# A change to a kernel

A Trainium2 kernel in raw Bass. Each change is traced through the code before it is run; then its result is given, and at the end why.

## The inputs

From the reference program:

~~~python
kernel_name = 'mk_flamingo_gated_d1_seqx_r8_7cd998'
~~~

The reference program's inputs, by name, type and shape:

~~~text
x: float32 [32, 56, 128]
ctx_1024: float32 [32, 1500, 128]
g_xattn: float32 [1]
g_ffn: float32 [1]
L0_xattn_qkv_w: float32 [384, 128]
L0_xattn_qkv_b: float32 [384]
L0_xattn_sa_out_w: float32 [128, 128]
L0_xattn_sa_out_b: float32 [128]
L0_xattn_in_proj_w: float32 [384, 128]
L0_xattn_in_proj_b: float32 [384]
L0_xattn_mha_out_w: float32 [128, 128]
L0_xattn_mha_out_b: float32 [128]
L0_xattn_lin1_w: float32 [512, 128]
L0_xattn_lin1_b: float32 [512]
L0_xattn_lin2_w: float32 [128, 512]
L0_xattn_lin2_b: float32 [128]
L0_xattn_ln1_g: float32 [128]
L0_xattn_ln1_b: float32 [128]
L0_xattn_ln2_g: float32 [128]
L0_xattn_ln2_b: float32 [128]
L0_xattn_ln3_g: float32 [128]
L0_xattn_ln3_b: float32 [128]
L0_ffn_router_w: float32 [4, 128, 4]
L0_ffn_router_b: float32 [4, 4]
L0_ffn_ln_g: float32 [4, 4, 128]
L0_ffn_ln_b: float32 [4, 4, 128]
L0_ffn_w1: float32 [4, 4, 128, 512]
L0_ffn_b1: float32 [4, 4, 512]
L0_ffn_w2: float32 [4, 4, 512, 128]
L0_ffn_b2: float32 [4, 4, 128]
~~~

## The kernel

This version passes the check below. Parts that the changes do not touch are left out, as marked.

~~~python
import concourse.bass as bass
from concourse import mybir
from contextlib import ExitStack
B, NQ, NKEY, C = 32, 56, 1500, 128
HEADS, HD = 8, 16
FF = 512
LAYERS, EXPERTS = 4, 4
TOK = B * NQ
P = 128
TP = PAIR = 2 * NQ
TILES = TOK // TP
KT, KP = 12, 125
QW = HEADS * NQ
STRIPS, SR = 4, 32
GROUPS, GT = 3, 4
KW = NKEY // GROUPS
CB = 8
CW = CB * NQ
CHUNKS = TOK // CW
CT = CW // TP
FT = FF // P
MS = 64.0
SQUARES = 9
COLUMNS = 10 + FT + LAYERS * EXPERTS
ROWS = 3 * P + LAYERS * EXPERTS + 2
EPS = 1e-5
WS = 64.0
def flamingo_block(nc, x, ctx_t, squares, columns, rows, dense, moe_columns, w1, w2, b2, out):
    f32, f16 = mybir.dt.float32, mybir.dt.float16
    ALU, ACT, AX = mybir.AluOpType, mybir.ActivationFunctionType, mybir.AxisListType
    add, sub, mul = ALU.add, ALU.subtract, ALU.mult
    es = ExitStack()
    with es:
        def sb(name, shape, dt=f32):
            return es.enter_context(nc.sbuf_tensor(name, shape, dt))
        def sem(name):
            return es.enter_context(nc.semaphore(name))
        ident = sb("ident", [P, P])
        ident_ms = sb("ident_ms", [P, P], f16)
        ones32 = sb("ones32", [P, P])
        scale_h = sb("scale_h", [P, P], f16)
        ones_w = sb("ones_w", [P, P], f16)
        ones_h = ones_w[:, 0:TP]
        neghalf = sb("neghalf", [P, CT])
# ... lines 45 to 73 left out
        at = [0]
        def early(words, dt=f32):
            v = q_region[:, at[0]:at[0] + words]
            at[0] += words
            return v if dt is f32 else v.bitcast(dt)
        k32 = [early(NKEY + 4) for i in range(2)]
        k16 = [early((NKEY + 4) // 2, f16) for i in range(2)]
        v_own = [early(KT * P).rearrange("p (t c) -> p t c", t=KT) for i in range(2)]
        probs = [early(GT * QW).rearrange("p (s n) -> p s n", s=STRIPS) for i in range(2)]
        t32 = [sb(f"t32_{i}", [P, NKEY]) for i in range(2)]
        qo = sb("qo", [P, B, PAIR])
        q16 = [sb(f"q16_{i}", [P, PAIR], f16) for i in range(2)]
        q32 = [sb(f"q32_{i}", [P, PAIR]) for i in range(2)]
        part_max = sb("part_max", [P, STRIPS, GROUPS])
        neg_max = sb("neg_max", [P, STRIPS])
        max_diag = sb("max_diag", [P, STRIPS, PAIR], f16)
        shift16 = [sb(f"shift16_{i}", [P, PAIR], f16) for i in range(2)]
        o_raw = sb("o_raw", [P, 2 * PAIR])
        inverse = sb("inverse", [P, PAIR])
        w1_raw = sb("w1_raw", [P, EXPERTS, FF])
        w2_raw = sb("w2_raw", [P, EXPERTS * FT, P])
        def region(chunk, words, dt=f32, at=0):
            v = q_region[:, chunk * CB * QW + at:chunk * CB * QW + at + words]
            return v if dt is f32 else v.bitcast(dt)
        EW, HW = EXPERTS * FF // 2, FT * CW
# ... lines 99 to 122 left out
        psum = es.enter_context(nc.psum_tensor("psum", [P, 8, 512], f32))
        bank = [psum[:, i, :] for i in range(8)]
# ... lines 125 to 128 left out
        consts_made, pool_step = sem("consts_made"), sem("pool_step")
# ... lines 130 to 132 left out
        y_tr, y_tr_evac, sa_mm, sa_added, z_tr, z_tr_evac = (sem(n) for n in ("y_tr", "y_tr_evac", "sa_mm", "sa_added", "z_tr", "z_tr_evac"))
        q_mm, q_done, q16_done, q32_done = sem("q_mm"), sem("q_done"), sem("q16_done"), sem("q32_done")
        k_mm, k_done, k16_done, v_mm, v_done = (sem(n) for n in ("k_mm", "k_done", "k16_done", "v_mm", "v_done"))
        max_mm, max_read, neg_ready, diag_ready, shift_mm, shift_ready = (
            sem(n) for n in ("max_mm", "max_read", "neg_ready", "diag_ready", "shift_mm", "shift_ready"))
        score_mm, prob_done, pv_mm, o_copied = (sem(n) for n in ("score_mm", "prob_done", "pv_mm", "o_copied"))
        inv_ready, ctx_done = sem("inv_ready"), sem("ctx_done")
        x_biased = sem("x_biased")
        ca_mm, ca_added, ca_back, x2_tr, x2_tr_evac = (sem(n) for n in ("ca_mm", "ca_added", "ca_back", "x2_tr", "x2_tr_evac"))
        ff_back = sem("ff_back")
# ... lines 143 to 153 left out
        LN_IN, LN_ONE, LN_TWO, LN_THREE, LN_OUTER = range(5)
        LN_SLOT = (0, 1, 0, 1, 2)
        BR = 32
        def chunk(c):
            return slice(CT * c, CT * (c + 1)) if is_int(c) else bass.ds(c * CT, CT)
        def tiles_of(bank_i):
            return bank[bank_i][0:TP, :].rearrange("p (t c) -> p t c", t=CT)
        def units_before(l, g, e):
            return g * EXPERTS + (CHUNKS * EXPERTS * l + e)
        def expert_groups(engine, body):
            for l in range(LAYERS):
                peeled = 2 if l == LAYERS - 1 else 1
                for g in range(peeled):
                    body(l, g)
                with engine.Fori(peeled, CHUNKS) as g:
                    body(l, g)
        def chained(engine, s, base):
            done = [0]
            def link(ins):
                done[0] += 1
                ins.then_inc(s, 1)
                engine.wait_ge(s, base + done[0])
            return link
        def router_terms(m):
            slot = m % 2 if is_int(m) and m < CHUNKS else 0
            return e_stds[0:TP, slot, :], lg_biases[0:TP, slot, :, :]
        def follower(l, g):
            if is_int(g, 0):
                return CHUNKS * l + CHUNKS - 1, l, CHUNKS - 1
            if l == LAYERS - 1:
                return None
            return g + (CHUNKS * (l + 1) - 1), l + 1, g - 1
        block = es.enter_context(nc.Block())
        def seq_pairs(engine, step):
            step(0, 0)
            step(1, 1)
            with engine.Fori(1, B // 2 - 1) as i:
                for par in range(2):
                    step(i * 2 + par, par)
            step(B - 2, 0)
            step(B - 1, 1)
        def is_int(b, v=None):
            return type(b) is int and (v is None or b == v)
        def one(v, b):
            return v[:, b, :] if is_int(b) else v[:, bass.ds(b, 1), :].rearrange("p o w -> p (o w)")
        K_BANKS, V_BANKS, SHIFT_BANK = (6, 7, 6), (6, 7, 5), 5
        M_BANKS = (5, 6, 7, 5, 6, 7, 5, 6, 5, 6, 7, 5)
        MAXES = STRIPS * GROUPS
        @block.sync
        def _(sp):
            x_v = x.rearrange("(t p) c -> p t c", p=TP)
            for c in range(CHUNKS):
                sp.dma_start(x_tm[0:TP, chunk(c), :], x_v[:, chunk(c), :]).then_inc(x_loaded[c], 16)
            for b in range(2):
                sp.dma_start(t32[b][:], ctx_t[b]).then_inc(t_loaded[b], 16)
            sp.dma_start(dense_s[:], dense).then_inc(w_loaded, 16)
            sp.dma_start(moe_columns_s[:], moe_columns).then_inc(moe_loaded, 16)
            sp.dma_start(w1_raw[:], w1[0]).then_inc(w1_loaded, 16)
            sp.dma_start(w2_raw[:], w2[0]).then_inc(w2_loaded, 16)
            for l in range(LAYERS):
                sp.wait_ge(b2_cleared, l + 1)
                for row in (0, BR):
                    sp.dma_start(b2_raw[l][row:row + 1, :], b2[l:l + 1, :]).then_inc(b2_loaded, 16)
            def load_t(b, par):
                if not is_int(b) or b >= 2:
                    sp.wait_ge(v_mm, (b - 1) * GROUPS)
                sp.dma_start(t32[par][:], ctx_t[b] if is_int(b) else ctx_t[bass.ds(b, 1), :, :].rearrange("o p n -> (o p) n")).then_inc(t_loaded[par], 16)
            with sp.Fori(1, B // 2) as i:
                for par in range(2):
                    load_t(i * 2 + par, par)
            for l in range(1, LAYERS):
                sp.wait_ge(w_split, 2 * EXPERTS * l - EXPERTS)
                sp.dma_start(w1_raw[:], w1[l]).then_inc(w1_loaded, 16)
                sp.wait_ge(w_split, 2 * EXPERTS * l)
                sp.dma_start(w2_raw[:], w2[l]).then_inc(w2_loaded, 16)
            out_v = out.rearrange("(t p) c -> p t c", p=TP)
            for g in range(CHUNKS):
                sp.wait_ge(out_ready, g + 1)
                sp.dma_start(out_v[:, chunk(g), :], x_tm[0:TP, chunk(g), :]).then_inc(out_stored, 16)
            sp.wait_ge(out_stored, 16 * CHUNKS)
        @block.gpsimd
        def _(pool):
            steps = [0]
            def step(ins):
                steps[0] += 1
                ins.then_inc(pool_step, 1)
                pool.wait_ge(pool_step, steps[0])
            step(nc.gpsimd.memset(ident[:], 0.0))
            step(nc.gpsimd.affine_select(out=ident[:], in_=ident[:], compare_op=ALU.not_equal, fill=1.0, base=0,
                                         pattern=[[-1, P]], channel_multiplier=1))
            nc.gpsimd.tensor_scalar(ident_ms[:], ident[:], 1.0 / MS, None, mul).then_inc(consts_made, 1)
            nc.gpsimd.memset(ones32[:], 1.0).then_inc(consts_made, 1)
            nc.gpsimd.memset(scale_h[:], MS / SR).then_inc(consts_made, 1)
            nc.gpsimd.memset(ones_w[:], 1.0).then_inc(consts_made, 1)
            for l in range(LAYERS):
                nc.gpsimd.memset(b2_raw[l][:, :], 0.0).then_inc(b2_cleared, 1)
            step(nc.gpsimd.memset(lower[:], 0.0))
            for e in range(1, EXPERTS):
                nc.gpsimd.memset(lower[:, e, 0:e], 1.0)
            nc.gpsimd.memset(gap[:], 0.0).then_inc(y_saved, 1)
            step(nc.gpsimd.memset(neghalf[:], -0.5))
            T = nc.gpsimd.tensor_tensor
            def scale(k, c):
                at = LN_SLOT[k], slice(CT * c, CT * (c + 1))
                pool.wait_ge(var_ready[k], c + 1)
                step(T(ln_scale[0:TP, *at], ln_var[0:TP, *at], neghalf[0:TP, :], ALU.pow))
                T(ln_shift[0:TP, *at], ln_neg[0:TP, *at], ln_scale[0:TP, *at], mul).then_inc(scale_ready[k], 1)
            for c in range(CHUNKS):
                scale(LN_IN, c)
# ... lines 263 to 278 left out
            def split_share(l, g):
                for k in (2 * g, 2 * g + 1):
                    split_piece(l, k)
# ... lines 282 to 291 left out
            def to_halves(b, par):
                for r in range(GROUPS):
                    pool.wait_ge(k_done, b * GROUPS + (r + 1))
                    keys = slice(r * KW, (r + 1) * KW)
                    T(k16[par][:, keys], k32[par][:, keys], ones32[:, 0:1].to_broadcast([P, KW]), mul).then_inc(k16_done, 1)
                    if r == 0:
                        pool.wait_ge(q_done, b // CB + 1 if is_int(b) else CHUNKS)
                        nc.gpsimd.tensor_copy(q16[par][:, :], one(qo, b)[:, 0:PAIR]).then_inc(q16_done, 1)
                nc.gpsimd.tensor_copy(q32[par][:, :], one(qo, b)[:, 0:PAIR]).then_inc(q32_done, 1)
            def sequence(b, par):
                if not (is_int(b) and b >= B - 2):
                    to_halves(b + 2, par)
                if is_int(b):
                    if b == 0:
                        split_ready(0)
                    for k in range(2):
                        split_piece(0, 2 * (b if b < 2 else b - (B - 4)) + k)
# ... lines 309 to 311 left out
            TS = nc.gpsimd.tensor_scalar
            E_LINKS = 6
# ... lines 314 to 367 left out
        def _(act):
            for dst, src in fold_loads:
                act.dma_start(dst, src).then_inc(fold_loaded, 16)
            def normalise(k, c, src, dst):
                act.wait_ge(scale_ready[k], c + 1)
                for i in range(CT):
                    t = CT * c + i
                    last = nc.scalar.activation(dst[0:TP, t, :], src(t, i), ACT.Identity, bias=ln_shift[0:TP, LN_SLOT[k], t:t + 1],
                                                scale=ln_scale[0:TP, LN_SLOT[k], t:t + 1])
                last.then_inc(normed[k], 1)
            def gained(c, bank_i, gain, s):
                a = {} if gain is None else {"scale": gain[:, 0:1], "bias": gain[:, 1:2]}
                nc.scalar.activation(f_t[:, c * CW:(c + 1) * CW], bank[bank_i][:, 0:CW], ACT.Identity, **a).then_inc(s, 1)
            def key_copy(b, par):
                for r in range(GROUPS):
                    act.wait_ge(k_mm, b * GROUPS + (r + 1))
                    nc.scalar.copy(k32[par][:, r * KW:(r + 1) * KW], bank[K_BANKS[r]][:, 0:KW]).then_inc(k_done, 1)
            def value_copy(b, par):
                for g in range(GROUPS):
                    act.wait_ge(v_mm, b * GROUPS + (g + 1))
                    nc.scalar.copy(v_own[par][0:KP, GT * g:GT * (g + 1), :],
                                   bank[V_BANKS[g]][0:KP, :].rearrange("p (t c) -> p t c", t=GT)).then_inc(v_done, 1)
            for c in range(CHUNKS):
                normalise(LN_IN, c, lambda t, i: x_tm[0:TP, t, :], y_tm)
            act.wait_ge(fold_loaded, 16 * len(fold_loads))
            nc.scalar.activation(gates, gates, ACT.Tanh).then_inc(gates_done, 1)
            act.wait_ge(w_loaded, 16)
            for s in range(CHUNKS + 2):
# ... lines 396 to 404 left out
                if 1 <= s <= CHUNKS:
                    act.wait_ge(z_tr, s)
                    gained(s - 1, 2, ln1_s, z_tr_evac)
            def probabilities(b, g, ring):
                act.wait_ge(score_mm, b * GROUPS + (g + 1))
                if not (is_int(b, 0) and g < 2):
                    act.wait_ge(pv_mm, b * GROUPS + (g - 1))
                nc.scalar.activation(probs[ring][0:KP, :, :], psum[0:KP, 0:STRIPS, 0:QW], ACT.Exp).then_inc(prob_done, 1)
            def copy_sums(b):
                act.wait_ge(pv_mm, b * GROUPS + GROUPS)
                if not is_int(b, 0):
                    act.wait_ge(ctx_done, b)
                nc.scalar.copy(o_raw[:, :], bank[4][:, 0:2 * PAIR]).then_inc(o_copied, 1)
            def sequence(b, par):
                probabilities(b, 0, par)
                if not is_int(b, 0):
                    copy_sums(b - 1)
                if not is_int(b, B - 1):
                    value_copy(b + 1, 1 - par)
                probabilities(b, 1, 1 - par)
                probabilities(b, 2, par)
                if not (is_int(b) and b >= B - 2):
                    key_copy(b + 2, par)
            seq_pairs(act, sequence)
            copy_sums(B - 1)
            def split_xt(m, g):
                act.wait_ge(xt_mm, m + 1)
                nc.scalar.copy(xt_hi[:, bass.ds(g * CW, CW)], bank[6][:, 0:CW]).then_inc(xthi_done, 1)
            def gate(m):
                act.wait_ge(gap_ready, m + 1)
                nc.scalar.activation(gap[0:TP], gap[0:TP], ACT.Tanh, scale=0.5).then_inc(gate_tanh, 1)
            def bank_tiles(i_bank):
                return lambda t, i: bank[i_bank][0:TP, i * P:(i + 1) * P]
# ... lines 438 to 495 left out
        def _(dve):
            steps = [0]
            def step(ins):
                steps[0] += 1
                ins.then_inc(vec_step, 1)
                dve.wait_ge(vec_step, steps[0])
            V = nc.vector
# ... lines 503 to 525 left out
            def queries(c):
                dve.wait_ge(q_mm, c + 1)
                for half in range(2):
                    last = V.tensor_scalar(qo[:, c * CB:(c + 1) * CB, half * NQ:(half + 1) * NQ],
                                           bank[3 + half][:, 0:CW].rearrange("p (b n) -> p b n", b=CB),
                                           bq_s[half], HD ** -0.5, add, mul)
                last.then_inc(q_done, 1)
            def maximum(b, k):
                dve.wait_ge(max_mm, b * MAXES + (k + 1))
                r, st = divmod(k, STRIPS)
                V.tensor_reduce(out=part_max[0:PAIR, st, r:r + 1], in_=bank[M_BANKS[k]][0:PAIR, 0:KW],
                                axis=AX.X, op=ALU.max).then_inc(max_read, 1)
            def shift(b, par):
                dve.wait_ge(max_read, b * MAXES + MAXES)
                V.tensor_reduce(out=neg_max[0:PAIR, :], in_=part_max[0:PAIR, :, :], axis=AX.X, op=ALU.max, negate=True).then_inc(neg_ready, 1)
                dve.wait_ge(neg_ready, b + 1)
                wide = [PAIR, STRIPS, PAIR]
                V.tensor_tensor(max_diag[0:PAIR, :, :], ident_ms[0:PAIR, None, 0:PAIR].to_broadcast(wide),
                                neg_max[0:PAIR, :, None].to_broadcast(wide), mul).then_inc(diag_ready, 1)
                dve.wait_ge(shift_mm, b + 1)
                V.tensor_copy(shift16[par][:, :], bank[SHIFT_BANK][:, 0:PAIR]).then_inc(shift_ready, 1)
            def fold_b1(l, bank_i):
                dve.wait_ge(b1_mm, l + 1)
                V.tensor_tensor(b1_fold[l % 2][:], bank[bank_i][:, 256:256 + EXPERTS * FT], b1_s[:, l, :], add).then_inc(b1_done, 1)
            dve.wait_ge(consts_made, 4)
            for s in range(CHUNKS + 2):
                if s < CHUNKS:
                    dve.wait_ge(normed[LN_IN], s + 1)
# ... lines 554 to 565 left out
                    V.tensor_scalar(g3_row, g3_row, gates[:, 0:1], None, mul)
                    V.tensor_scalar(b3_row, b3_row, gates[:, 0:1], None, mul).then_inc(rows_gated, 1)
            def divide(b):
                dve.wait_ge(o_copied, b + 1)
                V.reciprocal(inverse[:, :], o_raw[:, PAIR:2 * PAIR]).then_inc(inv_ready, 1)
                dve.wait_ge(inv_ready, b + 1)
                V.tensor_tensor(one(qo, b)[:, 0:PAIR], o_raw[:, 0:PAIR], inverse[:, :], mul).then_inc(ctx_done, 1)
            for k in range(MAXES):
                maximum(0, k)
            shift(0, 0)
            fold_b1(0, 0)
            def sequence(b, par):
                more = not is_int(b, B - 1)
                if more:
                    for k in range(8):
                        maximum(b + 1, k)
                if not is_int(b, 0):
                    divide(b - 1)
                if more:
                    for k in range(8, MAXES):
                        maximum(b + 1, k)
                    shift(b + 1, 1 - par)
            seq_pairs(dve, sequence)
            divide(B - 1)
            def to_residual(c, bank_i, bias, s):
                V.scalar_tensor_tensor(out=f_t[:, c * CW:(c + 1) * CW], in0=bank[bank_i][:, 0:CW], scalar=bias[:, 0:1],
                                       in1=f_t[:, c * CW:(c + 1) * CW], op0=add, op1=add).then_inc(s, 1)
            def bank_tiles(i_bank):
                return lambda t, i: bank[i_bank][0:TP, i * P:(i + 1) * P]
            def outer_residual(c):
                dve.wait_ge(normed[LN_THREE], c + 1)
                z, xc = z_tm[0:TP, chunk(c), :], x_tm[0:TP, chunk(c), :]
                step(V.tensor_tensor(z, z, g3_row[0:TP, None, :].to_broadcast([TP, CT, P]), mul))
                if c == 0:
                    dve.wait_ge(x_biased, 1)
                step(V.tensor_tensor(xc, xc, z, add))
                variances(LN_OUTER, c, lambda t, i: x_tm[0:TP, t, :])
            def e_statistics(m, src):
                if not is_int(m, 0):
                    dve.wait_ge(e_normed, m)
                for i in range(CT):
                    last = V.bn_stats(e_stats_s[0:TP, i, :], src(i))
                last.then_inc(e_stats, 1)
            def split_xt(m, g):
                dve.wait_ge(xthi_done, m + 1)
                V.tensor_tensor(xt_lo[:, bass.ds(g * CW, CW)], bank[6][:, 0:CW], xt_hi[:, bass.ds(g * CW, CW)], sub).then_inc(xtlo_done, 1)
            RANK_LINKS, WEIGH_LINKS = 9, 2
# ... lines 613 to 635 left out
            def weigh_experts(m, g):
                link = chained(dve, route_step, m * (RANK_LINKS + WEIGH_LINKS) + RANK_LINKS)
                dve.wait_ge(gate_tanh, m + 1)
                link(V.tensor_tensor(best[a], best[a], gap[a, :, None].to_broadcast(te), mul))
                link(V.tensor_tensor(best[a], best[a], picked[a], add))
                d = comb_s[a, g, :, :] if is_int(g) else comb_s[a, bass.ds(g, 1), :, :].rearrange("p o t e -> p (o t) e")
                V.tensor_scalar(d, best[a], 0.5 / WS, None, mul).then_inc(comb_ready, 1)
            def output_bias(l):
                if l == 0:
                    dve.wait_ge(b2_loaded, 16 * 2 * LAYERS)
                rows = slice(0, P)
                step(V.tensor_scalar(b2_raw[l][rows, :], b2_raw[l][rows, :], WS, None, mul))
                step(V.tensor_copy(b2_parts[l][rows, :], b2_raw[l][rows, :]))
                V.tensor_tensor(b2_parts[l][BR:BR + 1, :], b2_raw[l][BR:BR + 1, :], b2_parts[l][BR:BR + 1, :], sub).then_inc(b2_ready, 1)
            def dense_residual(c):
                dve.wait_ge(ff2_mm, c + 1)
                to_residual(c, 2, l2b_s, ff2_added)
                dve.wait_ge(ff_back, c + 1)
                variances(LN_THREE, c, bank_tiles(5))
# ... lines 655 to 678 left out
            def low_parts(l, g, e):
                u, par = units_before(l, g, e), e % 2
                dve.wait_ge(hhi_done, u + 1)
                V.tensor_tensor(h_lo[par], h32[par], h_hi[par], sub).then_inc(hlo_done, 1)
# ... lines 683 to 701 left out
            def finish(g):
                V.scalar_tensor_tensor(out=x_tm[0:TP, chunk(g), :], in0=y_grp[0:TP],
                                       scalar=gates[0:TP, 1:2], in1=x_tm[0:TP, chunk(g), :], op0=mul, op1=add).then_inc(out_ready, 1)
# ... lines 705 to 744 left out
        def _(pe):
            def mm(dst, lhs, rhs, start=True, stop=True):
                return nc.tensor.matmul(dst, lhs, rhs, start=start, stop=stop)
            pe.wait_ge(fold_loaded, 16 * len(fold_loads))
            pe.wait_ge(consts_made, 4)
            mm(bank[3][:, 0:128], sa_wv_s, sa_wot_s)
            mm(bank[3][:, 128:256], sa_bv_s[:, 0:1].to_broadcast([P, P]), sa_wot_s)
            mm(bank[3][:, 256:257], wot_s, bv_s[:])
            last = mm(bank[3][:, 260:276], ones32[:], rw_s)
            last.then_inc(folds_mm, 1)
            def to_features(c, src, bank_i, s):
                for i in range(CT):
                    last = nc.tensor.transpose(bank[bank_i][:, i * TP:(i + 1) * TP], src[0:TP, CT * c + i, :], ident[0:TP, 0:TP])
                last.then_inc(s, 1)
            def to_tokens(c, bank_i, s):
                for i in range(CT):
                    t = CT * c + i
                    last = nc.tensor.transpose(bank[bank_i][0:TP, i * P:(i + 1) * P], f_t[:, t * TP:(t + 1) * TP], ident[:])
                last.then_inc(s, 1)
            def queries(c):
                if c == 0:
                    pe.wait_ge(folds_done, 2)
                else:
                    pe.wait_ge(q_done, c)
                for half in range(2):
                    last = mm(bank[3 + half][:, 0:CW], wq_s[half], f_t[:, c * CW:(c + 1) * CW])
                last.then_inc(q_mm, 1)
            def key_rows(b, par, r):
                if r == 0:
                    pe.wait_ge(t_loaded[par], 16 * (b // 2 + 1) if is_int(b) else (b - par) * 8 + 16)
                mm(bank[K_BANKS[r]][:, 0:KW], wk_s, t32[par][:, r * KW:(r + 1) * KW]).then_inc(k_mm, 1)
            def value_tiles(b, par, g):
                for i in range(GT):
                    t = GT * g + i
                    last = mm(bank[V_BANKS[g]][0:KP, i * P:(i + 1) * P], t32[par][:, t * KP:(t + 1) * KP], wv_s)
                last.then_inc(v_mm, 1)
            def maximum(b, par, k):
                r, st = divmod(k, STRIPS)
                rows = slice(st * SR, (st + 1) * SR)
                if k == 0:
                    pe.wait_ge(q16_done, b + 1)
                if st == 0:
                    pe.wait_ge(k16_done, b * GROUPS + (r + 1))
                mm(bank[M_BANKS[k]][0:PAIR, 0:KW], q16[par][rows, :], k16[par][rows, r * KW:(r + 1) * KW]).then_inc(max_mm, 1)
            def spread_shift(b):
                pe.wait_ge(diag_ready, b + 1)
                for st in range(STRIPS):
                    last = mm(bank[SHIFT_BANK][st * SR:(st + 1) * SR, 0:PAIR], ones_w[0:PAIR, 0:SR], max_diag[0:PAIR, st, :])
                last.then_inc(shift_mm, 1)
            def scores(b, par, g):
                if g == 0:
                    pe.wait_ge(q32_done, b + 1)
                    pe.wait_ge(shift_ready, b + 1)
                if not (is_int(b, 0) and g == 0):
                    pe.wait_ge(prob_done, b * GROUPS + g)
                for st in range(STRIPS):
                    rows = slice(st * SR, (st + 1) * SR)
                    nc.tensor.matmul(bank[st][0:KP, 0:QW].rearrange("p (t n) -> p t n", t=GT), scale_h[rows, 0:KP],
                                     shift16[par][rows, None, :].to_broadcast([SR, GT, PAIR]), start=True, stop=False)
                for i in range(GT):
                    t = GT * g + i
                    for st in range(STRIPS):
                        rows = slice(st * SR, (st + 1) * SR)
                        last = mm(bank[st][0:KP, i * PAIR:(i + 1) * PAIR], k32[par][rows, t * KP:(t + 1) * KP],
                                  q32[par][rows, :], False, i == GT - 1)
                last.then_inc(score_mm, 1)
            def weighted(b, par, g, ring):
                pe.wait_ge(prob_done, b * GROUPS + (g + 1))
                if g == 0:
                    pe.wait_ge(v_done, b * GROUPS + GROUPS)
                    if not is_int(b, 0):
                        pe.wait_ge(o_copied, b)
                for i in range(GT):
                    t = GT * g + i
                    for st in range(STRIPS):
                        out_rows, p = slice(st * SR, (st + 1) * SR), probs[ring][0:KP, st, i * PAIR:(i + 1) * PAIR]
                        nc.tensor.matmul(bank[4][out_rows, 0:PAIR], v_own[par][0:KP, t, out_rows], p,
                                         start=t == 0, stop=t == KT - 1, skip_group_check=True)
                    for st in range(STRIPS):
                        out_rows, p = slice(st * SR, (st + 1) * SR), probs[ring][0:KP, st, i * PAIR:(i + 1) * PAIR]
                        last = nc.tensor.matmul(bank[4][out_rows, PAIR:2 * PAIR], ones32[0:KP, 0:SR], p,
                                                start=False, stop=t == KT - 1, skip_group_check=True)
                last.then_inc(pv_mm, 1)
            def fold_b1(l, bank_i, k0=0, k1=EXPERTS * FT):
                if k0 == 0:
                    pe.wait_ge(w1_loaded, 16 * (l + 1))
                    if l == 0:
                        pe.wait_ge(moe_loaded, 16)
                for k in range(k0, k1):
                    e, q = divmod(k, FT)
                    last = mm(bank[bank_i][:, 256 + k:257 + k], w1_raw[:, e, q * P:(q + 1) * P],
                              moe_b_s[:, EXPERTS * l + e:EXPERTS * l + e + 1])
                if k1 == EXPERTS * FT:
                    last.then_inc(b1_mm, 1)
            for s in range(CHUNKS + 2):
# ... lines 840 to 848 left out
                    queries(s - 2)
                if 1 <= s <= 2:
                    for r in range(GROUPS):
                        if s == 2 or r == 2:
                            pe.wait_ge(k_done, GROUPS + 1 if s == 2 and r == 2 else (GROUPS, GROUPS - 1, 1)[r])
                        key_rows(s - 1, s - 1, r)
                if s == 3:
                    for g in range(GROUPS):
                        if g == 0:
                            pe.wait_ge(k_done, 2 * GROUPS)
                        value_tiles(0, 0, g)
                if s < CHUNKS:
                    pe.wait_ge(y_tr_evac, s + 1)
                    if s:
# ... lines 863 to 869 left out
                    if s > 1:
                        pe.wait_ge(z_tr_evac, s - 1)
                    to_features(s - 1, z_tm, 2, z_tr)
            M_BEFORE = (None, None, None, 0, 1, 2, 3, 4, 6, 7, 5, 8)
            pe.wait_ge(v_done, GROUPS)
            for k in range(MAXES):
                if k >= 3:
                    pe.wait_ge(max_read, M_BEFORE[k] + 1)
                maximum(0, 0, k)
            fold_b1(0, 0)
            pe.wait_ge(max_read, MAXES)
            spread_shift(0)
            pe.wait_ge(b1_done, 1)
            pe.wait_ge(q_done, CHUNKS)
            def sequence(b, par):
                more, keys = not is_int(b, B - 1), not (is_int(b) and b >= B - 2)
                read = lambda k: pe.wait_ge(max_read, (b + 1) * MAXES + (k + 1))
                scores(b, par, 0)
                if more:
                    pe.wait_ge(shift_ready, b + 1)
                    maximum(b + 1, 1 - par, 0)
                    pe.wait_ge(k_done, b * GROUPS + 2 * GROUPS)
                    maximum(b + 1, 1 - par, 1)
                    maximum(b + 1, 1 - par, 2)
                    read(0)
                    maximum(b + 1, 1 - par, 3)
                if not is_int(b, 0):
                    weighted(b - 1, 1 - par, 2, 1 - par)
                if more:
                    for g in range(GROUPS):
                        read(g + 1)
                        value_tiles(b + 1, 1 - par, g)
                scores(b, par, 1)
                if more:
                    for k in range(4, 8):
                        if k < 7:
                            pe.wait_ge(v_done, b * GROUPS + (GROUPS + k - 3))
                        else:
                            read(4)
                        maximum(b + 1, 1 - par, k)
                weighted(b, par, 0, par)
                scores(b, par, 2)
                if more:
                    for k in range(8, MAXES):
                        if k < 10:
                            read(k - 2)
                        elif k == 10:
                            read(5)
                        else:
                            read(8)
                        maximum(b + 1, 1 - par, k)
                weighted(b, par, 1, 1 - par)
                if keys:
                    for r in range(2):
                        read(9 + r)
                        key_rows(b + 2, par, r)
                if more:
                    read(11)
                    spread_shift(b + 1)
                if keys:
                    pe.wait_ge(k_done, b * GROUPS + (2 * GROUPS + 1))
                    key_rows(b + 2, par, 2)
            seq_pairs(pe, sequence)
            weighted(B - 1, 1, 2, 1)
            def project(c, k0, k1):
                if k0 == 0:
                    pe.wait_ge(ctx_done, (c + 1) * CB)
                    if c:
                        pe.wait_ge(ca_added, c)
                for k in range(k0, k1):
                    last = mm(bank[0][:, 0:CW], wo_s[k], qo[:, c * CB:(c + 1) * CB, k * NQ:(k + 1) * NQ], k == 0, k == 1)
                if k1 == 2:
                    last.then_inc(ca_mm, 1)
            project(0, 0, 2)
            def transposes_e(m, g):
                pe.wait_ge(e_normed, m + 1)
                if not is_int(m, 0):
                    pe.wait_ge(xtlo_done, m)
                for i in range(CT):
                    last = nc.tensor.transpose(bank[6][:, i * TP:(i + 1) * TP], z_grp[0:TP, i, :], ident[0:TP, 0:TP])
                last.then_inc(xt_mm, 1)
# ... lines 951 to 1060 left out
_OUT = (B, NQ, C)
def kernel(**inputs):
# ... lines 1063 to 1069 left out
    ctx, out_w = a["ctx_1024"], a["L0_xattn_mha_out_w"]
    def own_heads(w, half):
        keep = _np.arange(C) // HD % 2 == half
        return _np.where(keep, w, _np.zeros_like(w))
    layout = {
        "x": a["x"].reshape(TOK, C),
        "ctx_t": ctx.transpose(0, 2, 1),
        "squares": _np.stack([qkv_w[2 * C:3 * C], a["L0_xattn_sa_out_w"].T, out_w.T,
                              own_heads(in_w[0:C].T, 0), own_heads(in_w[0:C].T, 1), in_w[C:2 * C].T, in_w[2 * C:3 * C].T]
                             + [own_heads(out_w, half).T for half in range(2)], 1),
        "columns": _np.concatenate([_np.stack([
            qkv_b[2 * C:3 * C], in_b[2 * C:3 * C], a["L0_xattn_mha_out_b"], a["L0_xattn_lin2_b"],
            a["L0_xattn_ln1_g"], a["L0_xattn_ln1_b"], a["L0_xattn_ln2_g"], a["L0_xattn_ln2_b"],
# ... lines 1083 to 1097 left out
    for name, v in layout.items():
        v = _np.ascontiguousarray(v)
        arrays[f"in_{name}"] = v
        args.append(nc.dram_tensor(f"in_{name}", v.shape, _mybir.dt.from_np(v.dtype), kind="ExternalInput").ap())
    args.append(nc.dram_tensor("out", (TOK, C), _mybir.dt.float32, kind="ExternalOutput").ap())
# ... lines 1103 to 1106 left out
~~~

## The check

Each version is built for the chip and then run in the instruction-level simulator with its race detector on. The run must end, and the outputs must be finite and agree with the reference within bounds. A version can fail by a data race, a semaphore race, a deadlock, NaN or inf, wrong values, a read of memory that it has not written, or a refusal by the build. The simulator fills memory that was never written with NaN and refuses most reads of bytes that still belong to an earlier tile.

## Change 1, to the kernel above

~~~diff
--- before.py
+++ after.py
@@ -36,8 +36,8 @@
         def sem(name):
             return es.enter_context(nc.semaphore(name))
         ident = sb("ident", [P, P])
-        ident_ms = sb("ident_ms", [P, P], f16)
         ones32 = sb("ones32", [P, P])
+        swap = sb("swap", [P, P])
         scale_h = sb("scale_h", [P, P], f16)
         ones_w = sb("ones_w", [P, P], f16)
         ones_h = ones_w[:, 0:TP]
@@ -78,7 +78,7 @@
             return v if dt is f32 else v.bitcast(dt)
         k32 = [early(NKEY + 4) for i in range(2)]
         k16 = [early((NKEY + 4) // 2, f16) for i in range(2)]
-        v_own = [early(KT * P).rearrange("p (t c) -> p t c", t=KT) for i in range(2)]
+        v_own = [early(KT * 2 * P).rearrange("p (t h w) -> p t h w", t=KT, h=HEADS) for i in range(2)]
         probs = [early(GT * QW).rearrange("p (s n) -> p s n", s=STRIPS) for i in range(2)]
         t32 = [sb(f"t32_{i}", [P, NKEY]) for i in range(2)]
         qo = sb("qo", [P, B, PAIR])
@@ -86,9 +86,8 @@
         q32 = [sb(f"q32_{i}", [P, PAIR]) for i in range(2)]
         part_max = sb("part_max", [P, STRIPS, GROUPS])
         neg_max = sb("neg_max", [P, STRIPS])
-        max_diag = sb("max_diag", [P, STRIPS, PAIR], f16)
         shift16 = [sb(f"shift16_{i}", [P, PAIR], f16) for i in range(2)]
-        o_raw = sb("o_raw", [P, 2 * PAIR])
+        o_raw = sb("o_raw", [P, PAIR])
         inverse = sb("inverse", [P, PAIR])
         w1_raw = sb("w1_raw", [P, EXPERTS, FF])
         w2_raw = sb("w2_raw", [P, EXPERTS * FT, P])
@@ -133,10 +132,10 @@
         y_tr, y_tr_evac, sa_mm, sa_added, z_tr, z_tr_evac = (sem(n) for n in ("y_tr", "y_tr_evac", "sa_mm", "sa_added", "z_tr", "z_tr_evac"))
         q_mm, q_done, q16_done, q32_done = sem("q_mm"), sem("q_done"), sem("q16_done"), sem("q32_done")
         k_mm, k_done, k16_done, v_mm, v_done = (sem(n) for n in ("k_mm", "k_done", "k16_done", "v_mm", "v_done"))
-        max_mm, max_read, neg_ready, diag_ready, shift_mm, shift_ready = (
-            sem(n) for n in ("max_mm", "max_read", "neg_ready", "diag_ready", "shift_mm", "shift_ready"))
+        max_mm, max_read, neg_ready, shift_mm, shift_ready = (
+            sem(n) for n in ("max_mm", "max_read", "neg_ready", "shift_mm", "shift_ready"))
         score_mm, prob_done, pv_mm, o_copied = (sem(n) for n in ("score_mm", "prob_done", "pv_mm", "o_copied"))
-        inv_ready, ctx_done = sem("inv_ready"), sem("ctx_done")
+        own_mm, inv_ready, ctx_done = sem("own_mm"), sem("inv_ready"), sem("ctx_done")
         x_biased = sem("x_biased")
         ca_mm, ca_added, ca_back, x2_tr, x2_tr_evac = (sem(n) for n in ("ca_mm", "ca_added", "ca_back", "x2_tr", "x2_tr_evac"))
         ff_back = sem("ff_back")
@@ -196,8 +195,8 @@
             return type(b) is int and (v is None or b == v)
         def one(v, b):
             return v[:, b, :] if is_int(b) else v[:, bass.ds(b, 1), :].rearrange("p o w -> p (o w)")
-        K_BANKS, V_BANKS, SHIFT_BANK = (6, 7, 6), (6, 7, 5), 5
-        M_BANKS = (5, 6, 7, 5, 6, 7, 5, 6, 5, 6, 7, 5)
+        K_BANKS, V_BANKS, SHIFT_BANK = (7, 7, 6), (7, 7, 7), 5
+        M_BANKS = (5, 6) * 6
         MAXES = STRIPS * GROUPS
         @block.sync
         def _(sp):
@@ -241,10 +240,13 @@
             step(nc.gpsimd.memset(ident[:], 0.0))
             step(nc.gpsimd.affine_select(out=ident[:], in_=ident[:], compare_op=ALU.not_equal, fill=1.0, base=0,
                                          pattern=[[-1, P]], channel_multiplier=1))
-            nc.gpsimd.tensor_scalar(ident_ms[:], ident[:], 1.0 / MS, None, mul).then_inc(consts_made, 1)
             nc.gpsimd.memset(ones32[:], 1.0).then_inc(consts_made, 1)
             nc.gpsimd.memset(scale_h[:], MS / SR).then_inc(consts_made, 1)
             nc.gpsimd.memset(ones_w[:], 1.0).then_inc(consts_made, 1)
+            upper = ident[:, :].rearrange("p (s a x) -> p s a x", s=STRIPS, a=2)[:, :, 1:2, :].to_broadcast([P, STRIPS, 2, HD])
+            nc.gpsimd.tensor_copy(swap[:, :].rearrange("p (s a x) -> p s a x", s=STRIPS, a=2), upper).then_inc(consts_made, 1)
+            for i in range(2):
+                nc.gpsimd.memset(v_own[i][0:KP, :, :, HD:SR], 1.0).then_inc(consts_made, 1)
             for l in range(LAYERS):
                 nc.gpsimd.memset(b2_raw[l][:, :], 0.0).then_inc(b2_cleared, 1)
             step(nc.gpsimd.memset(lower[:], 0.0))
@@ -385,8 +387,8 @@
             def value_copy(b, par):
                 for g in range(GROUPS):
                     act.wait_ge(v_mm, b * GROUPS + (g + 1))
-                    nc.scalar.copy(v_own[par][0:KP, GT * g:GT * (g + 1), :],
-                                   bank[V_BANKS[g]][0:KP, :].rearrange("p (t c) -> p t c", t=GT)).then_inc(v_done, 1)
+                    nc.scalar.copy(v_own[par][0:KP, GT * g:GT * (g + 1), :, 0:HD],
+                                   bank[V_BANKS[g]][0:KP, :].rearrange("p (t h w) -> p t h w", t=GT, h=HEADS)).then_inc(v_done, 1)
             for c in range(CHUNKS):
                 normalise(LN_IN, c, lambda t, i: x_tm[0:TP, t, :], y_tm)
             act.wait_ge(fold_loaded, 16 * len(fold_loads))
@@ -414,7 +416,7 @@
                 act.wait_ge(pv_mm, b * GROUPS + GROUPS)
                 if not is_int(b, 0):
                     act.wait_ge(ctx_done, b)
-                nc.scalar.copy(o_raw[:, :], bank[4][:, 0:2 * PAIR]).then_inc(o_copied, 1)
+                nc.scalar.copy(o_raw[:, :], bank[4][:, 0:PAIR]).then_inc(o_copied, 1)
             def sequence(b, par):
                 probabilities(b, 0, par)
                 if not is_int(b, 0):
@@ -538,16 +540,12 @@
             def shift(b, par):
                 dve.wait_ge(max_read, b * MAXES + MAXES)
                 V.tensor_reduce(out=neg_max[0:PAIR, :], in_=part_max[0:PAIR, :, :], axis=AX.X, op=ALU.max, negate=True).then_inc(neg_ready, 1)
-                dve.wait_ge(neg_ready, b + 1)
-                wide = [PAIR, STRIPS, PAIR]
-                V.tensor_tensor(max_diag[0:PAIR, :, :], ident_ms[0:PAIR, None, 0:PAIR].to_broadcast(wide),
-                                neg_max[0:PAIR, :, None].to_broadcast(wide), mul).then_inc(diag_ready, 1)
                 dve.wait_ge(shift_mm, b + 1)
-                V.tensor_copy(shift16[par][:, :], bank[SHIFT_BANK][:, 0:PAIR]).then_inc(shift_ready, 1)
+                V.tensor_scalar(shift16[par][:, :], bank[SHIFT_BANK][:, 0:PAIR], 1.0 / MS, None, mul).then_inc(shift_ready, 1)
             def fold_b1(l, bank_i):
                 dve.wait_ge(b1_mm, l + 1)
                 V.tensor_tensor(b1_fold[l % 2][:], bank[bank_i][:, 256:256 + EXPERTS * FT], b1_s[:, l, :], add).then_inc(b1_done, 1)
-            dve.wait_ge(consts_made, 4)
+            dve.wait_ge(consts_made, 6)
             for s in range(CHUNKS + 2):
                 if s < CHUNKS:
                     dve.wait_ge(normed[LN_IN], s + 1)
@@ -566,9 +564,10 @@
                     V.tensor_scalar(g3_row, g3_row, gates[:, 0:1], None, mul)
                     V.tensor_scalar(b3_row, b3_row, gates[:, 0:1], None, mul).then_inc(rows_gated, 1)
             def divide(b):
+                dve.wait_ge(own_mm, b + 1)
+                V.reciprocal(inverse[:, :], bank[SHIFT_BANK][:, P:P + PAIR]).then_inc(inv_ready, 1)
+                dve.wait_ge(inv_ready, b + 1)
                 dve.wait_ge(o_copied, b + 1)
-                V.reciprocal(inverse[:, :], o_raw[:, PAIR:2 * PAIR]).then_inc(inv_ready, 1)
-                dve.wait_ge(inv_ready, b + 1)
                 V.tensor_tensor(one(qo, b)[:, 0:PAIR], o_raw[:, 0:PAIR], inverse[:, :], mul).then_inc(ctx_done, 1)
             for k in range(MAXES):
                 maximum(0, k)
@@ -577,14 +576,11 @@
             def sequence(b, par):
                 more = not is_int(b, B - 1)
                 if more:
-                    for k in range(8):
+                    for k in range(MAXES):
                         maximum(b + 1, k)
+                    shift(b + 1, 1 - par)
                 if not is_int(b, 0):
                     divide(b - 1)
-                if more:
-                    for k in range(8, MAXES):
-                        maximum(b + 1, k)
-                    shift(b + 1, 1 - par)
             seq_pairs(dve, sequence)
             divide(B - 1)
             def to_residual(c, bank_i, bias, s):
@@ -746,7 +742,7 @@
             def mm(dst, lhs, rhs, start=True, stop=True):
                 return nc.tensor.matmul(dst, lhs, rhs, start=start, stop=stop)
             pe.wait_ge(fold_loaded, 16 * len(fold_loads))
-            pe.wait_ge(consts_made, 4)
+            pe.wait_ge(consts_made, 6)
             mm(bank[3][:, 0:128], sa_wv_s, sa_wot_s)
             mm(bank[3][:, 128:256], sa_bv_s[:, 0:1].to_broadcast([P, P]), sa_wot_s)
             mm(bank[3][:, 256:257], wot_s, bv_s[:])
@@ -773,11 +769,12 @@
                 if r == 0:
                     pe.wait_ge(t_loaded[par], 16 * (b // 2 + 1) if is_int(b) else (b - par) * 8 + 16)
                 mm(bank[K_BANKS[r]][:, 0:KW], wk_s, t32[par][:, r * KW:(r + 1) * KW]).then_inc(k_mm, 1)
-            def value_tiles(b, par, g):
-                for i in range(GT):
+            def value_tiles(b, par, g, i0=0, i1=GT):
+                for i in range(i0, i1):
                     t = GT * g + i
                     last = mm(bank[V_BANKS[g]][0:KP, i * P:(i + 1) * P], t32[par][:, t * KP:(t + 1) * KP], wv_s)
-                last.then_inc(v_mm, 1)
+                if i1 == GT:
+                    last.then_inc(v_mm, 1)
             def maximum(b, par, k):
                 r, st = divmod(k, STRIPS)
                 rows = slice(st * SR, (st + 1) * SR)
@@ -787,9 +784,10 @@
                     pe.wait_ge(k16_done, b * GROUPS + (r + 1))
                 mm(bank[M_BANKS[k]][0:PAIR, 0:KW], q16[par][rows, :], k16[par][rows, r * KW:(r + 1) * KW]).then_inc(max_mm, 1)
             def spread_shift(b):
-                pe.wait_ge(diag_ready, b + 1)
+                pe.wait_ge(neg_ready, b + 1)
                 for st in range(STRIPS):
-                    last = mm(bank[SHIFT_BANK][st * SR:(st + 1) * SR, 0:PAIR], ones_w[0:PAIR, 0:SR], max_diag[0:PAIR, st, :])
+                    last = mm(bank[SHIFT_BANK][st * SR:(st + 1) * SR, 0:PAIR], neg_max[0:PAIR, st:st + 1].to_broadcast([PAIR, SR]),
+                              ident[0:PAIR, 0:PAIR])
                 last.then_inc(shift_mm, 1)
             def scores(b, par, g):
                 if g == 0:
@@ -808,23 +806,25 @@
                         last = mm(bank[st][0:KP, i * PAIR:(i + 1) * PAIR], k32[par][rows, t * KP:(t + 1) * KP],
                                   q32[par][rows, :], False, i == GT - 1)
                 last.then_inc(score_mm, 1)
-            def weighted(b, par, g, ring):
-                pe.wait_ge(prob_done, b * GROUPS + (g + 1))
-                if g == 0:
-                    pe.wait_ge(v_done, b * GROUPS + GROUPS)
-                    if not is_int(b, 0):
-                        pe.wait_ge(o_copied, b)
-                for i in range(GT):
+            def weighted(b, par, g, ring, i0=0, i1=GT):
+                if i0 == 0:
+                    pe.wait_ge(prob_done, b * GROUPS + (g + 1))
+                    if g == 0:
+                        pe.wait_ge(v_done, b * GROUPS + GROUPS)
+                        if not is_int(b, 0):
+                            pe.wait_ge(o_copied, b)
+                for i in range(i0, i1):
                     t = GT * g + i
-                    for st in range(STRIPS):
-                        out_rows, p = slice(st * SR, (st + 1) * SR), probs[ring][0:KP, st, i * PAIR:(i + 1) * PAIR]
-                        nc.tensor.matmul(bank[4][out_rows, 0:PAIR], v_own[par][0:KP, t, out_rows], p,
-                                         start=t == 0, stop=t == KT - 1, skip_group_check=True)
-                    for st in range(STRIPS):
-                        out_rows, p = slice(st * SR, (st + 1) * SR), probs[ring][0:KP, st, i * PAIR:(i + 1) * PAIR]
-                        last = nc.tensor.matmul(bank[4][out_rows, PAIR:2 * PAIR], ones32[0:KP, 0:SR], p,
-                                                start=False, stop=t == KT - 1, skip_group_check=True)
-                last.then_inc(pv_mm, 1)
+                    for half in range(2):
+                        for st in range(STRIPS):
+                            last = nc.tensor.matmul(bank[4][st * SR:(st + 1) * SR, half * NQ:(half + 1) * NQ], v_own[par][0:KP, t, 2 * st + half, :],
+                                                    probs[ring][0:KP, st, i * PAIR + half * NQ:i * PAIR + (half + 1) * NQ],
+                                                    start=t == 0 and half == 0, stop=t == KT - 1, skip_group_check=True)
+                if i1 == GT:
+                    last.then_inc(pv_mm, 1)
+            def swap_sums(b):
+                pe.wait_ge(o_copied, b + 1)
+                mm(bank[SHIFT_BANK][:, P:P + PAIR], swap[:, :], o_raw[:, :]).then_inc(own_mm, 1)
             def fold_b1(l, bank_i, k0=0, k1=EXPERTS * FT):
                 if k0 == 0:
                     pe.wait_ge(w1_loaded, 16 * (l + 1))
@@ -849,13 +849,19 @@
                     queries(s - 2)
                 if 1 <= s <= 2:
                     for r in range(GROUPS):
-                        if s == 2 or r == 2:
-                            pe.wait_ge(k_done, GROUPS + 1 if s == 2 and r == 2 else (GROUPS, GROUPS - 1, 1)[r])
+                        if s == 2 and r == 0:
+                            pe.wait_ge(k_done, GROUPS - 1)
+                        elif r == 1:
+                            pe.wait_ge(k_done, (s - 1) * GROUPS + 1)
+                        elif s == 2:
+                            pe.wait_ge(k_done, GROUPS)
                         key_rows(s - 1, s - 1, r)
                 if s == 3:
                     for g in range(GROUPS):
                         if g == 0:
                             pe.wait_ge(k_done, 2 * GROUPS)
+                        else:
+                            pe.wait_ge(v_done, g)
                         value_tiles(0, 0, g)
                 if s < CHUNKS:
                     pe.wait_ge(y_tr_evac, s + 1)
@@ -870,67 +876,71 @@
                     if s > 1:
                         pe.wait_ge(z_tr_evac, s - 1)
                     to_features(s - 1, z_tm, 2, z_tr)
-            M_BEFORE = (None, None, None, 0, 1, 2, 3, 4, 6, 7, 5, 8)
-            pe.wait_ge(v_done, GROUPS)
             for k in range(MAXES):
-                if k >= 3:
-                    pe.wait_ge(max_read, M_BEFORE[k] + 1)
+                if k >= 2:
+                    pe.wait_ge(max_read, k - 1)
                 maximum(0, 0, k)
             fold_b1(0, 0)
-            pe.wait_ge(max_read, MAXES)
             spread_shift(0)
             pe.wait_ge(b1_done, 1)
             pe.wait_ge(q_done, CHUNKS)
             def sequence(b, par):
                 more, keys = not is_int(b, B - 1), not (is_int(b) and b >= B - 2)
-                read = lambda k: pe.wait_ge(max_read, (b + 1) * MAXES + (k + 1))
+                def maxima(k):
+                    if k == 0:
+                        if not (is_int(b) and b < 2):
+                            pe.wait_ge(inv_ready, b - 1)
+                        pe.wait_ge(k_done, b * GROUPS + 2 * GROUPS)
+                    else:
+                        pe.wait_ge(max_read, (b + 1) * MAXES + k)
+                    maximum(b + 1, 1 - par, k)
+                    maximum(b + 1, 1 - par, k + 1)
                 scores(b, par, 0)
                 if more:
-                    pe.wait_ge(shift_ready, b + 1)
-                    maximum(b + 1, 1 - par, 0)
-                    pe.wait_ge(k_done, b * GROUPS + 2 * GROUPS)
-                    maximum(b + 1, 1 - par, 1)
-                    maximum(b + 1, 1 - par, 2)
-                    read(0)
-                    maximum(b + 1, 1 - par, 3)
+                    maxima(0)
                 if not is_int(b, 0):
                     weighted(b - 1, 1 - par, 2, 1 - par)
                 if more:
-                    for g in range(GROUPS):
-                        read(g + 1)
-                        value_tiles(b + 1, 1 - par, g)
+                    value_tiles(b + 1, 1 - par, 0, 0, 2)
+                    maxima(2)
+                    value_tiles(b + 1, 1 - par, 0, 2, 4)
                 scores(b, par, 1)
                 if more:
-                    for k in range(4, 8):
-                        if k < 7:
-                            pe.wait_ge(v_done, b * GROUPS + (GROUPS + k - 3))
-                        else:
-                            read(4)
-                        maximum(b + 1, 1 - par, k)
-                weighted(b, par, 0, par)
+                    maxima(4)
+                    pe.wait_ge(v_done, b * GROUPS + (GROUPS + 1))
+                    value_tiles(b + 1, 1 - par, 1)
+                weighted(b, par, 0, par, 0, 2)
+                if more:
+                    maxima(6)
+                weighted(b, par, 0, par, 2, 4)
+                if more:
+                    pe.wait_ge(v_done, b * GROUPS + (GROUPS + 2))
+                    value_tiles(b + 1, 1 - par, 2)
+                    maxima(8)
                 scores(b, par, 2)
+                if keys:
+                    pe.wait_ge(v_done, b * GROUPS + 2 * GROUPS)
+                    key_rows(b + 2, par, 0)
                 if more:
-                    for k in range(8, MAXES):
-                        if k < 10:
-                            read(k - 2)
-                        elif k == 10:
-                            read(5)
-                        else:
-                            read(8)
-                        maximum(b + 1, 1 - par, k)
+                    maxima(10)
                 weighted(b, par, 1, 1 - par)
                 if keys:
-                    for r in range(2):
-                        read(9 + r)
-                        key_rows(b + 2, par, r)
+                    pe.wait_ge(k_done, b * GROUPS + (2 * GROUPS + 1))
+                    key_rows(b + 2, par, 1)
+                if not is_int(b, 0):
+                    if more:
+                        pe.wait_ge(neg_ready, b + 2)
+                    else:
+                        pe.wait_ge(inv_ready, B - 2)
+                    swap_sums(b - 1)
                 if more:
-                    read(11)
                     spread_shift(b + 1)
                 if keys:
-                    pe.wait_ge(k_done, b * GROUPS + (2 * GROUPS + 1))
                     key_rows(b + 2, par, 2)
             seq_pairs(pe, sequence)
             weighted(B - 1, 1, 2, 1)
+            pe.wait_ge(inv_ready, B - 1)
+            swap_sums(B - 1)
             def project(c, k0, k1):
                 if k0 == 0:
                     pe.wait_ge(ctx_done, (c + 1) * CB)
@@ -1071,12 +1081,17 @@
     def own_heads(w, half):
         keep = _np.arange(C) // HD % 2 == half
         return _np.where(keep, w, _np.zeros_like(w))
+    def own_rows(half):
+        w, at = _np.zeros((P, C), out_w.dtype), out_w.T.reshape(4, 2, HD, C)
+        for st in range(4):
+            w[32 * st:32 * st + HD] = at[st, half]
+        return w
     layout = {
         "x": a["x"].reshape(TOK, C),
         "ctx_t": ctx.transpose(0, 2, 1),
         "squares": _np.stack([qkv_w[2 * C:3 * C], a["L0_xattn_sa_out_w"].T, out_w.T,
                               own_heads(in_w[0:C].T, 0), own_heads(in_w[0:C].T, 1), in_w[C:2 * C].T, in_w[2 * C:3 * C].T]
-                             + [own_heads(out_w, half).T for half in range(2)], 1),
+                             + [own_rows(half) for half in range(2)], 1),
         "columns": _np.concatenate([_np.stack([
             qkv_b[2 * C:3 * C], in_b[2 * C:3 * C], a["L0_xattn_mha_out_b"], a["L0_xattn_lin2_b"],
             a["L0_xattn_ln1_g"], a["L0_xattn_ln1_b"], a["L0_xattn_ln2_g"], a["L0_xattn_ln2_b"],
~~~

### Trace

1. Hunks in order.
   - Buffers: `ident_ms` and `max_diag` go, `swap` [P,P] f32 arrives, `o_raw` halves, `v_own` doubles to `KT * 2 * P` words.
   - Semaphores: `diag_ready` goes, `own_mm` arrives.
   - Banks: K (7,7,6), V (7,7,7), M 5/6 alternating, shift 5.
   - Pool: builds `swap`, sets columns `HD:SR` of `v_own` to 1.0; `consts_made` target is 6.
   - ACT: `value_copy` fills `0:HD`; `copy_sums` copies PAIR columns.
   - DVE: `shift` drops the diagonal and scales by 1/MS; `divide` reads bank 5 columns 128:240 and runs after `shift`.
   - PE: `spread_shift` uses broadcast `neg_max` against `ident`; `weighted` splits by half; `swap_sums` is new; prologue and `sequence` waits are rewritten.
   - Host: `own_rows` replaces `own_heads` for the output weight.

2. Space. The `early` words are 2·1504 + 2·752 + 2·3072 + 2·1792 = 14240. `region(chunk, …)` strides CB·QW = 3584, and CHUNKS is 4, so four strides give 14336. The declaration of `q_region` is left out, as are the later region views and `split_piece`. Whether one of those overlays words 11168 to 14240 during attention cannot be settled from the printed lines. Named SBUF falls: `swap` adds 512 bytes, while `ident_ms`, `max_diag` and `o_raw` give back 256 + 896 + 448.

3. Constants. Increments to `consts_made`: `ones32`, `scale_h`, `ones_w`, `swap`, two memsets, so six, and both DVE and PE wait for 6. `swap` reads `ident` after `step(...)` waited for the affine select. Since `weighted` reads `v_own` only on PE after that wait, the ones are written before use. ACT writes the disjoint columns 0:16.

4. Do the numbers still mean the same? For strip st and half, the stationary is `v_own[..., 2*st+half, :]`, 32 columns: 16 values, 16 ones. Bank 4 rows st·32..+15 hold weighted values and rows +16..+31 hold the sum. `swap[k,(s,a,x)] = ident[k,(s,1,x)]`, so row (s,a,x) of the product is o_raw row (s,1,x), the sum, for both a. The quotient is right in lower rows and 1 in upper rows. `own_rows` puts head (st, half) at rows 32st..+15 and zeros above, matching `qo` columns of that half. Values agree.

5. Written bits in bank 4. Start holds only at `t == 0 and half == 0`, once per strip, and each strip is its own quadrant. The Trainium skill's PSUM page says such a start clears the bank's bits in that quadrant, so half 1 at t=0 finds clear bits and overwrites, then adds. The split call with i0=2 has t≥2 and never restarts.

6. The shift. Output [m,n] = Σk neg_max[k]·ident[k,n] = neg_max[n]; then 1/MS in f16, as before. `spread_shift(b)` waits `neg_ready >= b+1`, hence all twelve maxima read. `neg_max` is rewritten only after `shift` waited `shift_mm`. The DVE wait on `neg_ready` vanished along with its only DVE reader.

7. Prologue keys. s=1: r=0 bank 7 first use; r=1 waits `k_done` 1; r=2 bank 6 first use. s=2: r=0 waits 2 (bank 7 freed), r=1 waits 4, r=2 waits 3. Each names the previous tenant's copy. The old code also needed 4 within s=2, so ACT must already reach `key_copy(1)` there.

8. Prologue values. Do the new waits `v_done` 1 and 2 inside s=3 stall? `value_copy(0,0)` is in left-out ACT lines; those precede the printed `act.wait_ge(z_tr, s)`. Placed at s=3 it runs before the wait on z_tr 3, which PE issues after these tiles, so no cycle. Placed at s=4 it would. The printed lines do not show which.

9. The removed `pe.wait_ge(v_done, GROUPS)`. In `sequence(0)`, `value_tiles(1, 1, 0, 0, 2)` writes bank 7 while `value_copy(0,0)` g=2 last read it. PE at s=4 waits `z_tr_evac` 3, an ACT instruction from ACT's s=3, behind the copy if the copy sits there. ACT's queue is strict FIFO by the Trainium skill's PSUM page, and this kernel already signals whole ACT batches by the last instruction. The order therefore follows under the placement of step 8.

10. Prologue maxima. k=2 waits `max_read` 1 (bank 5), k=3 waits 2 (bank 6), up to k=11 waiting 10. Correct for an alternating pair.

11. Bank 5, middle trip b=10. `scores` waits `shift_ready` 11, so the old shift is read. `maxima(0)` waits `inv_ready` 9, from `divide(8)`, whose sums `swap_sums(8)` wrote in trip 9. Then `swap_sums(9)` waits `neg_ready` 12, so all maxima of 11 are read before columns 128:240 are written. `spread_shift(11)` then writes 0:112; its start clears bits, not data. DVE touches bank 5 only after `shift_mm` 12, which follows both PE writes, and PE returns only after `shift_ready` and `inv_ready`. No bank conflict remains.

12. Bank 6. `maximum(11, 1)` comes after `k_done` 36, covering key part 2 of b=11. Key part 2 of b=12 comes after `spread_shift(11)`, which waited `neg_ready`; this holds at b=0 too, where the swap branch is skipped.

13. Bank 7, b=10. Tiles g=0 follow `k_done` 36; g=1 waits `v_done` 34 = 11·3+1; g=2 waits 35; key 0 of b=12 waits 36; key 1 waits `k_done` 37 = 12·3+1. Every tenant is copied first.

14. Deadlock in the trip. ACT order: probabilities(10,0), copy_sums(9), value_copy(11), probabilities(10,1), (10,2), key_copy(12). PE issues all three value groups before `scores(b, par, 2)` needs `prob_done` 32. Key 1 needs key_copy(12,0), after probabilities(10,2), which needs `pv_mm` 31, from `weighted(b, par, 0, …, 2, 4)` earlier. `swap_sums(9)` needs `o_copied` 10, which needs `ctx_done` 9 from DVE trip 9. DVE's `shift(11)` needs `shift_mm`, which PE reaches without `divide(9)`. No cycle.

15. Write-after-read. `o_raw` is rewritten after `ctx_done`; that follows `own_mm`, so PE's read is finished. `v_own[1-par]` is rewritten after `pv_mm` b·3. `k32[par]` is rewritten after `score_mm` of trip b. `k16`, `q16` and `q32` wait on `k_done` of b+2, whose matmuls PE issues behind the old readers.

16. Last trip. b=31: `swap_sums(30)` waits `inv_ready` 30, from `divide(29)` in DVE trip 30. After the loop, `inv_ready` 31 comes from `divide(30)` in DVE trip 31, then `swap_sums(31)` needs `o_copied` 32 from the final `copy_sums`. It terminates. b=1 skips the `inv_ready` wait and no sums exist yet.

17. Legality. Pool touches SBUF only. DVE's reciprocal takes one PSUM input. A stationary with step 0 also appears as `sa_bv_s[:, 0:1].to_broadcast`. All outputs fit one bank.

18. No printed line yields a fault. The riskiest new access is the reuse of bank 5 for maxima, shift and sums together; `pe.wait_ge(inv_ready, b - 1)` and `pe.wait_ge(neg_ready, b + 2)`, together with the `shift_ready` wait and with `swap_sums` ahead of `spread_shift`, so that `shift_mm` follows both PE writes, close it. Residual doubt lies in left-out lines: region overlays under the larger `v_own`, and the place of `value_copy(0,0)`. The forecast is that the version passes.

Verdict before the run: it passes the check (chance of passing: 80 in 100).

### Result

The version passed the check. It also gave the right result on a Trainium2 chip.

## Why change 1 passed

A near version failed with a data race:

~~~text
PsumBankConflict: PSUM bank conflict (core 0): DVE READ(psum) and the earlier PE WRITE(psum) both use PSUM bank 5, partitions 0-31, and nothing orders them: the earlier instruction is PE instruction #452 and engine DVE is only synchronized with PE instructions through #451.
Prior Instruction I-4794 :  PE Matmult wait:S[o_copied]>=1 out=[dt.float32@psum_set+2688:[[4096, 128], [1, 112]]] in=[dt.float32@o_raw_set:[[112, 128], [1, 112]], dt.float32@swap_set:[[128, 128], [1, 128]]] start_tensor_calc=True stop_tensor_calc=True tile_size=(128, 128) tile_position=(0, 0)  update:S[own_mm]++1
[cut]
~~~

From that version to this one:

~~~diff
--- before.py
+++ after.py
@@ -928,8 +928,12 @@
                     pe.wait_ge(k_done, b * GROUPS + (2 * GROUPS + 1))
                     key_rows(b + 2, par, 1)
+                if not is_int(b, 0):
+                    if more:
+                        pe.wait_ge(neg_ready, b + 2)
+                    else:
+                        pe.wait_ge(inv_ready, B - 2)
+                    swap_sums(b - 1)
                 if more:
                     spread_shift(b + 1)
-                if not is_int(b, 0):
-                    swap_sums(b - 1)
                 if keys:
                     key_rows(b + 2, par, 2)
~~~

The tightest place is bank 5. It now holds maxima, the spread shift in columns 0:112 and the swapped sums in columns 128:240. The near version called `swap_sums(b - 1)` after `spread_shift(b + 1)`. `shift_mm` then released DVE's `tensor_scalar` on `bank[SHIFT_BANK][:, 0:PAIR]`, while the swap matmul, which waited only for `o_copied`, was still free to write the same bank.

The message fits. I-4794 is `swap_sums(0)`, since it waits `S[o_copied]>=1`, and is PE #452. DVE was synchronized only through #451, likely the last matmul of `spread_shift(2)`. The DVE read is likely the one in `shift(2)`; the message does not print it.

The rule comes from the message and the Trainium skill's PSUM page: two engines on one bank and quadrant must be ordered, even at disjoint columns.

In the passing version `swap_sums(b - 1)` stands first. Matmuls complete in program order, so `dve.wait_ge(shift_mm, b + 1)` covers both PE writes. `pe.wait_ge(neg_ready, b + 2)` places the swap after every DVE read of the maxima. Without a `spread_shift`, the last trip uses `pe.wait_ge(inv_ready, B - 2)`, and DVE reads next behind `own_mm`. The next reuse waits for `shift_ready` and `inv_ready`.

The trace in hindsight. The forecast was right. Step 11 decided it: "DVE touches bank 5 only after `shift_mm` 12, which follows both PE writes" is the order that the near version lacks, and `neg_ready` 12 guards the other side. Recounted: 14240 early words, `inv_ready` 9 at b=10, `v_done` 34 to 36, `k_done` 37, and `inv_ready` 30 and 31 at the end all agree. Steps 2, 8 and 9 rested on left-out lines: the region overlays and the place of `value_copy(0,0)`. Step 7's "first use" of banks 6 and 7 also rests partly on left-out prologue lines. The pass settles the stall in step 8 and shows no harm from the overlays or the removed `v_done` wait in the simulator; the chip run gave the right result as well.

To carry over. When a change puts a second matmul result into a PSUM bank that another engine reads, check that the reader's semaphore comes from the last matmul into that bank, and that the first new write waits for the reader's earlier reads, even where the columns are disjoint.
